# A change to a kernel

A Trainium2 kernel in Tile for eight cores. Each change is traced through the code before it is run; then its result is given, and at the end why.

## The inputs

From the reference program:

~~~python
kernel_name = 'mk_sandwich_d1_jaxref_r4_9d0476'
~~~

The reference program's inputs, by name, type and shape, before any split over the cores:

~~~text
L0_attn_x: bfloat16 [4, 1024, 256]
L0_attn_W_dq: bfloat16 [64, 256]
L0_attn_W_uq: bfloat16 [256, 64]
L0_attn_W_dkv: bfloat16 [64, 256]
L0_attn_W_uk: bfloat16 [256, 64]
L0_attn_W_uv: bfloat16 [256, 64]
L0_attn_W_o: bfloat16 [256, 256]
L0_ffn_Wg: bfloat16 [256, 8]
L0_ffn_gamma: bfloat16 [8, 256]
L0_ffn_beta: bfloat16 [8, 256]
L0_ffn_W1: bfloat16 [8, 256, 1024]
L0_ffn_b1: bfloat16 [8, 1024]
L0_ffn_W2: bfloat16 [8, 1024, 256]
L0_ffn_b2: bfloat16 [8, 256]
~~~

## The kernel

This version passes the check below.

~~~python
import itertools
import numpy as np
import ml_dtypes
import concourse.bass as bass
from concourse import mybir
F32 = mybir.dt.float32
BF16 = mybir.dt.bfloat16
F16 = mybir.dt.float16
ALU = mybir.AluOpType
ACTF = mybir.ActivationFunctionType
AX = mybir.AxisListType
def input_shard_spec():
    return {"L0_attn_x": (("core_a", "core_b"), None, None)}
def kernel(tc, ins, outs):
    nc = tc.nc
    out = outs[0]
    x = ins["L0_attn_x"]
    NE, D, FF = 8, 256, 1024
    C = 112
    p_idx = np.arange(128)
    ident_np = np.eye(128, dtype=np.float32).astype(ml_dtypes.bfloat16)
    blk_np = np.repeat((p_idx[:, None] // 16 == np.arange(8)[None, :])[:, :, None], 128, axis=2)
    blk_np = blk_np.reshape(128, 1024).astype(np.float16)
    dm = np.zeros((2, 128, 64), np.float32)
    for hh in range(2):
        dm[hh] = np.where(p_idx[:, None] <= 2 * np.arange(64)[None, :] + hh, 0.0, -60000.0)
    dm_np = dm.astype(np.float16)
    tri_np = (p_idx[:, None] < p_idx[None, :]).astype(np.float32)
    pack_np = np.concatenate(
        [tri_np, np.ones((128, 128)), np.tile(np.arange(1, C + 1)[None, :], (128, 1))],
        axis=1,
    ).astype(ml_dtypes.bfloat16)
    dmq_np = np.zeros((2, 128, 1792), np.float32)
    for hh in range(2):
        dmq_np[hh] = np.where(np.arange(1792)[None, :] - 768 <= 2 * p_idx[:, None] + hh, 0.0, -1e30)
    dmq_d = nc.inline_tensor(dmq_np.astype(ml_dtypes.bfloat16), name="c_dmq")
    id_d = nc.inline_tensor(ident_np, name="c_id")
    pack_d = nc.inline_tensor(pack_np, name="c_pack")
    blk_d = nc.inline_tensor(blk_np, name="c_blk")
    dm_d = nc.inline_tensor(dm_np, name="c_dm")
    half = nc.sync.partition_id() % 2
    half_pe = nc.tensor.partition_id() % 2
    with tc.block(schedule_with_timeline_sim=True):
        with (
            tc.sbuf_pool(name="const", bufs=1) as cp,
            tc.sbuf_pool(name="work", bufs=2) as wp,
            tc.sbuf_pool(name="prob", bufs=4) as pp,
            tc.psum_pool(name="ps_s", bufs=2) as ps_s,
            tc.psum_pool(name="ps_o", bufs=1) as ps_o,
            tc.psum_pool(name="ps_m", bufs=1) as ps_m,
            tc.psum_pool(name="ps_f", bufs=2) as ps_f,
        ):
            x_sb = cp.tile([128, 8, 256], BF16, name="x_sb")
            x_own = cp.tile([128, 4, 256], BF16, name="x_own")
            xv = x[0].rearrange("(t p) c -> p t c", p=128)
            nc.sync.dma_start(out=x_sb[:, 0:2, :], in_=xv[:, 0:2, :])
            wdq = cp.tile([64, 256], BF16, name="wdq")
            wdkv = cp.tile([64, 256], BF16, name="wdkv")
            wuq = cp.tile([128, 2, 64], BF16, name="wuq")
            wuk = cp.tile([128, 2, 64], BF16, name="wuk")
            wuv = cp.tile([128, 2, 64], BF16, name="wuv")
            wo = cp.tile([128, 2, 256], BF16, name="wo")
            ident_t = cp.tile([128, 128], BF16, name="ident")
            ident = ident_t[:]
            pack = cp.tile([128, 256 + C], BF16, name="pack")
            tri = pack[:, 0:128]
            ones = pack[:, 128:256]
            iota1 = pack[:, 256 : 256 + C]
            nc.scalar.dma_start(out=ident, in_=id_d[:])
            nc.scalar.dma_start(out=wdkv[:], in_=ins["L0_attn_W_dkv"][:])
            nc.sync.dma_start(out=wdq[:], in_=ins["L0_attn_W_dq"][:])
            nc.scalar.dma_start(out=wuq[:], in_=ins["L0_attn_W_uq"][:].rearrange("(a p) l -> p a l", p=128))
            nc.sync.dma_start(out=wuk[:], in_=ins["L0_attn_W_uk"][:].rearrange("(a p) l -> p a l", p=128))
            blk = cp.tile([128, 8, 128], F16, name="blk")
            nc.scalar.dma_start(out=blk[:], in_=blk_d[:].rearrange("p (i q) -> p i q", i=8))
            nc.sync.dma_start(out=x_sb[:, 2:4, :], in_=xv[:, 2:4, :])
            dmask = cp.tile([128, 64], F16, name="dmask")
            nc.sync.dma_start(out=dmask[:], in_=dm_d[bass.ds(half, 1), :, :].squeeze(0))
            nc.scalar.dma_start(out=wuv[:], in_=ins["L0_attn_W_uv"][:].rearrange("(a p) l -> p a l", p=128))
            nc.scalar.dma_start(out=wo[:], in_=ins["L0_attn_W_o"][:].rearrange("(a p) l -> p a l", p=128))
            nc.sync.dma_start(out=x_sb[:, 4:8, :], in_=xv[:, 4:8, :])
            xo = x[0].rearrange("(j p h) c -> h p j c", p=128, h=2)
            nc.sync.dma_start(out=x_own[:], in_=xo[bass.ds(half, 1), :, :, :].squeeze(0))
            nc.sync.dma_start(out=pack[:], in_=pack_d[:])
            nhalf = cp.tile([128, 8], F32, name="nhalf")
            nc.gpsimd.memset(nhalf[:], -0.5)
            warm = cp.tile([128, 1], F32, name="warm")
            nc.scalar.activation(warm[:], nhalf[:, 0:1], ACTF.Exp)
            wg = cp.tile([128, 2, 8], BF16, name="wg")
            nc.sync.dma_start(out=wg[:], in_=ins["L0_ffn_Wg"][:].rearrange("(a p) e -> p a e", p=128))
            vecs = cp.tile([128, 128], BF16, name="vecs")
            nc.gpsimd.memset(vecs[:], 0.0)
            nc.sync.dma_start(out=vecs[0:16, :], in_=ins["L0_ffn_gamma"][:].rearrange("e (a p) -> (e a) p", p=128))
            nc.sync.dma_start(out=vecs[16:32, :], in_=ins["L0_ffn_beta"][:].rearrange("e (a p) -> (e a) p", p=128))
            nc.sync.dma_start(out=vecs[32:96, :], in_=ins["L0_ffn_b1"][:].rearrange("e (a p) -> (e a) p", p=128))
            nc.sync.dma_start(out=vecs[96:112, :], in_=ins["L0_ffn_b2"][:].rearrange("e (a p) -> (e a) p", p=128))
            w1 = cp.tile([128, NE, 2, FF], BF16, name="w1")
            w2 = cp.tile([128, NE, 8, D], BF16, name="w2")
            for e in range(NE):
                nc.sync.dma_start(out=w1[:, e], in_=ins["L0_ffn_W1"][e].rearrange("(a p) f -> p a f", p=128))
                nc.sync.dma_start(out=w2[:, e], in_=ins["L0_ffn_W2"][e].rearrange("(a p) d -> p a d", p=128))
            ident16 = cp.tile([128, 128], F16, name="ident16")
            nc.scalar.copy(ident16[:], ident)
            v_aug = cp.tile([128, 8, 16, 17], BF16, name="v_aug")
            nc.gpsimd.memset(v_aug[:, :, :, 16:17], 1.0)
            def rpow(dst, src, eps):
                n = src.shape[-1]
                t = wp.tile([128, 8], F32, name="rp_t")
                nc.vector.tensor_scalar(t[:, 0:n], src, eps, None, ALU.add)
                nc.gpsimd.tensor_tensor(dst, t[:, 0:n], nhalf[:, 0:n], ALU.pow)
            wT = cp.tile([128, 2, 128], BF16, name="wT")
            pw = ps_f.tile([128, 2, 128], BF16, tag="f")
            for a in range(2):
                nc.tensor.transpose(pw[:, a, 0:64], wdq[:, a * 128 : (a + 1) * 128], ident[0:64, 0:64])
                nc.tensor.transpose(pw[:, a, 64:128], wdkv[:, a * 128 : (a + 1) * 128], ident[0:64, 0:64])
            nc.scalar.copy(wT[:], pw[:])
            wuqT = cp.tile([64, 2, 128], BF16, name="wuqT")
            pu = ps_f.tile([64, 2, 128], BF16, tag="f")
            for a in range(2):
                nc.tensor.transpose(pu[:, a, :], wuq[:, a, :], ident)
            nc.scalar.copy(wuqT[:], pu[:])
            z16 = cp.tile([64, 64], F16, name="z16")
            pz = ps_m.tile([64, 64], F32, tag="m")
            for a in range(2):
                nc.tensor.matmul(pz[:], lhsT=wuq[:, a, :], rhs=wuk[:, a, :], start=(a == 0), stop=(a == 1))
            nc.scalar.copy(z16[:], pz[:])
            mk = cp.tile([64, 256], F16, name="mk")
            pm = ps_f.tile([64, 256], F32, tag="f")
            nc.tensor.matmul(pm[:], lhsT=z16[:], rhs=wdq[:], start=True, stop=True)
            nc.scalar.copy(mk[:], pm[:])
            woT = cp.tile([128, 2, 256], BF16, name="woT")
            veff = cp.tile([64, 256], F16, name="veff")
            def prep_veff():
                pwo = ps_f.tile([128, 2, 256], BF16, tag="f")
                for a in range(2):
                    for b in range(2):
                        nc.tensor.transpose(pwo[:, a, b * 128 : (b + 1) * 128], wo[:, b, a * 128 : (a + 1) * 128], ident)
                nc.scalar.copy(woT[:], pwo[:])
                pv = ps_m.tile([64, 256], F32, tag="m")
                for a in range(2):
                    nc.tensor.matmul(pv[:], lhsT=wuv[:, a, :], rhs=woT[:, a, :], start=(a == 0), stop=(a == 1))
                nc.scalar.copy(veff[:], pv[:])
            vecT = cp.tile([128, 112], F32, name="vecT")
            b1T = cp.tile([128, 64], BF16, name="b1T")
            gbT = cp.tile([128, 2, 2, 8], F32, name="gbT")
            nb1 = cp.tile([128, 64], F32, name="nb1")
            def prep_vecs():
                pvt = ps_f.tile([128, 128], BF16, tag="f")
                nc.tensor.transpose(pvt[:], vecs[:], ident)
                nc.vector.tensor_copy(vecT[:], pvt[:, 0:112])
                nc.vector.tensor_copy(b1T[:], pvt[:, 32:96])
                nc.gpsimd.tensor_copy(gbT[:], vecT[:, 0:32].rearrange("p (n e a) -> p n a e", n=2, a=2))
                nc.gpsimd.tensor_scalar(nb1[:], vecT[:, 32:96], -1.0, 0.0, ALU.mult, ALU.add)
            kT = cp.tile([128, 2, 1024], F16, name="kT")
            qm_all = cp.tile([128, 4, 2, 8, 128], F16, name="qm_all")
            def prep(j):
                on_act = nc.scalar.copy
                on_dve = nc.vector.tensor_copy
                early = on_act if j < 2 else on_dve
                h = wp.tile([128, 2, 256], F16, name="h")
                mv = wp.tile([128, 2, 2], F32, name="mv")
                rs = wp.tile([128, 2], F32, name="rs")
                for u in range(2):
                    st = wp.tile([128, 6], F32, name="st")
                    nc.vector.bn_stats(out=st[:], in_=x_sb[:, 2 * j + u, :])
                    nc.vector.bn_aggr(out=mv[:, u, :], in_=st[:])
                rpow(rs[:], mv[:, :, 1], 1e-5)
                if j == 0:
                    for u in range(2):
                        nc.vector.tensor_scalar(
                            h[:, u, :], x_sb[:, 2 * j + u, :], mv[:, u, 0:1], rs[:, u : u + 1], ALU.subtract, ALU.mult
                        )
                else:
                    nmr = wp.tile([128, 2], F32, name="nmr")
                    nc.vector.scalar_tensor_tensor(nmr[:], mv[:, :, 0], -1.0, rs[:], ALU.mult, ALU.mult)
                    for u in range(2):
                        nc.gpsimd.tensor_scalar(
                            h[:, u, :], x_sb[:, 2 * j + u, :], rs[:, u : u + 1], nmr[:, u : u + 1], ALU.mult, ALU.add
                        )
                ph = ps_f.tile([128, 2, 256], F16, tag="f")
                for u in range(2):
                    for a in range(2):
                        nc.tensor.transpose(
                            ph[:, a, u * 128 : (u + 1) * 128], h[:, u, a * 128 : (a + 1) * 128], ident16[:]
                        )
                hT = wp.tile([128, 2, 256], F16, name="hT")
                on_dve(hT[:], ph[:])
                pc = ps_f.tile([64, 256], F32, tag="f")
                for a in range(2):
                    nc.tensor.matmul(pc[:], lhsT=wT[:, a, 64:128], rhs=hT[:, a, :], start=(a == 0), stop=(a == 1))
                pa = ps_m.tile([64, 128], F32, tag="m")
                for a in range(2):
                    own = hT[:, a, :].rearrange("p (q h) -> p q h", h=2)[:, :, bass.ds(half_pe, 1)]
                    nc.tensor.matmul(
                        pa[:], lhsT=wT[:, a, 0:64], rhs=own.rearrange("p q h -> p (q h)"), start=(a == 0), stop=(a == 1)
                    )
                ca = wp.tile([64, 256], F16, name="ca")
                on_dve(ca[:], pc[:])
                aq = wp.tile([64, 128], F16, name="aq")
                early(aq[:], pa[:])
                pq = ps_f.tile([128, 2, 128], F32, tag="f")
                for g in range(2):
                    nc.tensor.matmul(pq[:, g, :], lhsT=wuqT[:, g, :], rhs=aq[:], start=True, stop=True)
                pk = ps_f.tile([128, 2, 256], F32, tag="f")
                for g in range(2):
                    nc.tensor.matmul(pk[:, g, :], lhsT=mk[:, g * 128 : (g + 1) * 128], rhs=ca[:], start=True, stop=True)
                qT = wp.tile([128, 2, 128], F16, name="qT")
                on_dve(qT[:], pq[:])
                early(kT[:, 0, j * 256 : (j + 1) * 256], pk[:, 0, :])
                qm = qm_all[:, j]
                for g in range(2):
                    eng = nc.gpsimd if (j > 1 or (j == 1 and g == 1)) else nc.vector
                    eng.tensor_tensor(
                        qm[:, g], qT[:, g, :].unsqueeze(1).to_broadcast([128, 8, 128]), blk[:], ALU.mult
                    )
                    if g == 0:
                        early(kT[:, 1, j * 256 : (j + 1) * 256], pk[:, 1, :])
                if j == 0:
                    prep_veff()
                pvv = ps_m.tile([128, 2, 256], F32, tag="m")
                for u in range(2):
                    nc.tensor.matmul(pvv[:, u, :], lhsT=ca[:, u * 128 : (u + 1) * 128], rhs=veff[:], start=True, stop=True)
                on_act(v_aug[:, 2 * j : 2 * j + 2, :, 0:16], pvv[:].rearrange("p u (h d) -> p u h d", d=16))
            pend = [cp.tile([128, 16, 128], BF16, name=f"pend{i}") for i in range(2)]
            def attention(j, hook=None):
                qm = qm_all[:, j]
                o = ps_o.tile([128, 16, 17], F32, name="o")
                first = [True]
                chunks = [(kb, g) for kb in range(2 * j + 1) for g in range(2)] + [(2 * j + 1, None)]
                def scores(kb, g):
                    s = ps_s.tile([128, 2, 512], F32, name="s")
                    end = g is None
                    masked = kb >= 2 * j
                    for n in range(2):
                        gg = n if end else g
                        rhs = qm[:, gg, :, 64:128] if end else qm[:, gg, 4 * n : 4 * n + 4, :]
                        nc.tensor.matmul(
                            s[:, n, :],
                            lhsT=kT[:, gg, kb * 128 : (kb + 1) * 128],
                            rhs=rhs,
                            start=True,
                            stop=not masked,
                        )
                        if masked:
                            nh = 8 if end else 4
                            dst = s[:, n, :].rearrange("p (i q) -> p i q", i=nh)[:, :, 0:64]
                            nc.tensor.matmul(
                                dst,
                                lhsT=ident16[:],
                                rhs=dmask[:].unsqueeze(1).to_broadcast([128, nh, 64]),
                                start=False,
                                stop=True,
                            )
                    if not end:
                        p = pp.tile([128, 8, 128], BF16, name="p")
                        nc.scalar.activation(
                            p[:], s[:].rearrange("p a (i q) -> p (a i) q", q=128), ACTF.Exp, scale=0.25
                        )
                    else:
                        p = pend[j % 2]
                        nc.scalar.activation(
                            p[:, :, 64:128], s[:].rearrange("p a (i q) -> p (a i) q", q=64), ACTF.Exp, scale=0.25
                        )
                    return p
                def pvmm(kb, g, p, last):
                    heads = range(16) if g is None else range(8 * g, 8 * g + 8)
                    for n, hd in enumerate(heads):
                        nc.tensor.matmul(
                            o[:, hd, :],
                            lhsT=p[:, n, :],
                            rhs=v_aug[:, kb, hd, :],
                            start=first[0],
                            stop=last,
                            skip_group_check=True,
                        )
                        first[0] = False
                prev = None
                for c in chunks:
                    p = scores(*c)
                    if prev is not None:
                        pvmm(*prev, False)
                    if hook is not None:
                        hook()
                    prev = (*c, p)
                pvmm(*prev, True)
                return o
            x1 = cp.tile([128, 4, 256], F32, name="x1")
            sh = cp.tile([128, 4], F32, name="sh")
            xf = cp.tile([128, 4, 256], F32, name="xf")
            xh = cp.tile([128, 4, 256], F16, name="xh")
            cw16 = cp.tile([128, 4, 8], F16, name="cw16")
            mask = cp.tile([128, 4, 8], BF16, name="mask")
            oh = cp.tile([128, 4, NE, C], BF16, name="oh")
            iota8 = cp.tile([128, 8], F32, name="iota8")
            nc.gpsimd.iota(iota8[:], pattern=[[1, 8]], base=0, channel_multiplier=0, allow_small_or_imprecise_dtypes=True)
            rl_all = cp.tile([128, 4, 16], F32, name="rl_all")
            pos_all = cp.tile([128, 4, 8], BF16, name="pos_all")
            etile = cp.tile([128, 1], F32, name="etile")
            nc.gpsimd.memset(etile[:], float(np.e))
            def at(t, j):
                return t[:, j] if isinstance(j, int) else t[:, bass.ds(j, 1)].squeeze(1)
            def post(j, o, fb=None):
                x1j, shj, xoj = at(x1, j), at(sh, j).unsqueeze(1), at(x_own, j)
                if fb is None:
                    rl, xfj, xhj, cwj = rl_all[:, j, :], xf[:, j, :], xh[:, j, :], cw16[:, j, :]
                else:
                    rl, xfj, xhj, cwj = fb
                nc.vector.reciprocal(rl, o[:, :, 16])
                y = wp.tile([128, 16, 16], F32, name="y")
                nc.vector.tensor_tensor(y[:], o[:, :, 0:16], rl.unsqueeze(2).to_broadcast([128, 16, 16]), ALU.mult)
                yf = y[:].rearrange("p h d -> p (h d)")
                st = wp.tile([128, 6], F32, name="st2")
                mv = wp.tile([128, 2], F32, name="mv2")
                rs = wp.tile([128, 1], F32, name="rs2")
                nc.vector.bn_stats(out=st[:], in_=yf)
                nc.vector.bn_aggr(out=mv[:], in_=st[:])
                rpow(rs[:], mv[:, 1:2], 1e-5)
                nc.vector.scalar_tensor_tensor(x1j, yf, rs[:, 0:1], xoj, ALU.mult, ALU.add)
                nc.gpsimd.tensor_tensor(shj, mv[:, 0:1], rs[:], ALU.mult)
                st1 = wp.tile([128, 6], F32, name="st3")
                mv1 = wp.tile([128, 2], F32, name="mv3")
                r1 = wp.tile([128, 1], F32, name="r1")
                nc.vector.bn_stats(out=st1[:], in_=x1j)
                nc.vector.bn_aggr(out=mv1[:], in_=st1[:])
                rpow(r1[:], mv1[:, 1:2], 1e-5)
                nc.vector.tensor_scalar(xfj, x1j, mv1[:, 0:1], r1[:, 0:1], ALU.subtract, ALU.mult)
                vx = wp.tile([128, 1], F32, name="vx")
                nc.vector.tensor_scalar(vx[:], r1[:], r1[:, 0:1], mv1[:, 1:2], ALU.mult, ALU.mult)
                rh = wp.tile([128, 1], F32, name="rh")
                rpow(rh[:], vx[:], 1e-6)
                rinv = wp.tile([128, 1], F32, name="rinv")
                nc.vector.reciprocal(rinv[:], rh[:])
                nc.vector.tensor_scalar(xhj, xfj, rh[:, 0:1], None, ALU.mult)
                px = ps_m.tile([128, 2, 128], F16, tag="m")
                for a in range(2):
                    nc.tensor.transpose(px[:, a, :], xhj[:, a * 128 : (a + 1) * 128], ident16[:])
                xhT = wp.tile([128, 2, 128], F16, name="xhT")
                nc.vector.tensor_copy(xhT[:], px[:])
                pg = ps_m.tile([128, 8], F32, tag="m")
                for a in range(2):
                    nc.tensor.matmul(pg[:], lhsT=xhT[:, a, :], rhs=wg[:, a, :], start=(a == 0), stop=(a == 1))
                top = wp.tile([128, 8], F32, name="top")
                nc.vector.max(out=top[:], in_=pg[:])
                ix = wp.tile([128, 8], mybir.dt.uint32, name="ix")
                nc.vector.max_index(out=ix[:], in_max=top[:], in_values=pg[:])
                ixf = wp.tile([128, 2], F32, name="ixf")
                nc.vector.tensor_copy(ixf[:], ix[:, 0:2])
                dlt = wp.tile([128, 1], F32, name="dlt")
                nc.vector.tensor_scalar(dlt[:], top[:, 1:2], top[:, 0:1], rinv[:, 0:1], ALU.subtract, ALU.mult)
                ex = wp.tile([128, 1], F32, name="ex")
                nc.gpsimd.tensor_tensor(ex[:], etile[:], dlt[:], ALU.pow)
                wts = wp.tile([128, 2], F32, name="wts")
                nc.vector.tensor_scalar(wts[:, 1:2], ex[:], 1.0, None, ALU.add)
                nc.vector.reciprocal(wts[:, 0:1], wts[:, 1:2])
                nc.vector.tensor_tensor(wts[:, 1:2], ex[:], wts[:, 0:1], ALU.mult)
                c1 = wp.tile([128, 8], F32, name="c1")
                nc.vector.tensor_scalar(c1[:], iota8[:], ixf[:, 0:1], wts[:, 0:1], ALU.is_equal, ALU.mult)
                c2 = wp.tile([128, 8], F32, name="c2")
                nc.vector.tensor_scalar(c2[:], iota8[:], ixf[:, 1:2], wts[:, 1:2], ALU.is_equal, ALU.mult)
                nc.vector.tensor_tensor(cwj, c1[:], c2[:], ALU.add)
                if fb is not None:
                    return
                nc.vector.tensor_scalar(mask[:, j, :], cw16[:, j, :], 0.0, None, ALU.is_gt)
                pr = ps_m.tile([128, 8], F32, tag="m")
                nc.tensor.matmul(pr[:], lhsT=tri, rhs=mask[:, j, :], start=True, stop=(j % 2 == 0))
                if j % 2 == 1:
                    nc.tensor.matmul(pr[:], lhsT=ones, rhs=mask[:, j - 1, :], start=False, stop=True)
                pos = pos_all[:, j, :]
                nc.vector.scalar_tensor_tensor(pos, pr[:], 1.0, mask[:, j, :], ALU.add, ALU.mult)
                nc.vector.tensor_tensor(
                    oh[:, j],
                    iota1.unsqueeze(1).to_broadcast([128, NE, C]),
                    pos.unsqueeze(2).to_broadcast([128, NE, C]),
                    ALU.is_equal,
                )
            b2p = cp.tile([8, 256], F16, name="b2p")
            def prep_b2():
                pb = ps_f.tile([128, 2, 8], F32, tag="f")
                for e in range(NE):
                    for a in range(2):
                        for f in range(8):
                            nc.tensor.matmul(
                                pb[:, a, e : e + 1],
                                lhsT=w2[:, e, f, a * 128 : (a + 1) * 128],
                                rhs=b1T[:, 8 * e + f : 8 * e + f + 1],
                                start=(f == 0),
                                stop=(f == 7),
                            )
                    yield
                bt = wp.tile([128, 2, 8], F16, name="bt")
                nc.vector.tensor_tensor(bt[:], pb[:], vecT[:, 96:112].rearrange("p (e a) -> p a e", a=2), ALU.add)
                pbt = ps_m.tile([8, 256], F16, tag="m")
                for a in range(2):
                    nc.tensor.transpose(pbt[:, a * 128 : (a + 1) * 128], bt[:, a, :], ident16[:])
                nc.vector.tensor_copy(b2p[:], pbt[:])
                yield
            acc = cp.tile([128, 4, 256], F32, name="acc")
            outb = cp.tile([128, 4, 256], BF16, name="outb")
            def ffn(j0, late):
                tiles = (j0, j0 + 1)
                def evac_copy(dst, src):
                    if late:
                        nc.scalar.copy(dst, src)
                    else:
                        nc.vector.tensor_copy(dst, src)
                xn = wp.tile([128, 2, NE, C], BF16, name="xn", bufs=1)
                for hf in range(2):
                    for a in range(2):
                        px = ps_f.tile([128, 4, C], F32, tag="f")
                        for n, j in enumerate(tiles):
                            nc.tensor.matmul(
                                px[:],
                                lhsT=xh[:, j, a * 128 : (a + 1) * 128],
                                rhs=oh[:, j, 4 * hf : 4 * hf + 4, :],
                                start=(n == 0),
                                stop=(n == 1),
                            )
                        if late and hf == 1:
                            for i in range(4):
                                e = 4 * hf + i
                                ga = vecT[:, 2 * e + a : 2 * e + a + 1]
                                be = vecT[:, 16 + 2 * e + a : 17 + 2 * e + a]
                                nc.scalar.activation(xn[:, a, e, :], px[:, i, :], ACTF.Identity, bias=be, scale=ga)
                        else:
                            gb = [
                                gbT[:, n, a, 4 * hf : 4 * hf + 4].unsqueeze(2).to_broadcast([128, 4, C])
                                for n in range(2)
                            ]
                            xg = wp.tile([128, 4, C], F32, name="xg")
                            nc.vector.tensor_tensor(xg[:], px[:], gb[0], ALU.mult)
                            nc.gpsimd.tensor_tensor(xn[:, a, 4 * hf : 4 * hf + 4, :], xg[:], gb[1], ALU.add)
                        yield
                oht = wp.tile([128, 2, NE, 128], BF16, name="oht", bufs=1)
                cwT = wp.tile([8, 2, 128], F16, name="cwT")
                pws = ps_f.tile([128, 8], F32, tag="f")
                for e in range(NE):
                    for n, j in enumerate(tiles):
                        nc.tensor.matmul(
                            pws[0:C, e : e + 1], lhsT=oh[:, j, e, :], rhs=cw16[:, j, e : e + 1], start=(n == 0), stop=(n == 1)
                        )
                wsl = wp.tile([128, 8], F32, name="wsl")
                nc.vector.tensor_copy(wsl[0:C, :], pws[0:C, :])
                for n, j in enumerate(tiles):
                    pt = ps_f.tile([128, NE, 128], BF16, tag="f")
                    for e in range(NE):
                        nc.tensor.transpose(pt[0:C, e, :], oh[:, j, e, :], ident)
                    evac_copy(oht[0:C, n], pt[0:C])
                    pct = ps_m.tile([8, 128], F16, tag="m")
                    nc.tensor.transpose(pct[:], cw16[:, j, :], ident16[:])
                    evac_copy(cwT[:, n, :], pct[:])
                    yield
                eo = wp.tile([128, NE, 256], BF16, name="eo", bufs=1)
                def mm1(e):
                    hT = wp.tile([128, 8, C], BF16, name="hT_ffn", bufs=3)
                    if late or e > 0:
                        pl = ps_s.tile([128, 2, 512], F32, name="s")
                        halves = [pl[:, hf, 0 : 4 * C].rearrange("p (f c) -> p f c", c=C) for hf in range(2)]
                    else:
                        halves = [None, None]
                    for hf in range(2):
                        ph = halves[hf]
                        if ph is None:
                            pht = ps_f.tile([128, 4, C], F32, tag="f")
                            ph = pht[:]
                        for i in range(4):
                            f = 4 * hf + i
                            for a in range(2):
                                nc.tensor.matmul(
                                    ph[:, i, :],
                                    lhsT=w1[:, e, a, f * 128 : (f + 1) * 128],
                                    rhs=xn[:, a, e, :],
                                    start=(a == 0),
                                    stop=(a == 1),
                                )
                        nc.vector.tensor_tensor(
                            hT[:, 4 * hf : 4 * hf + 4, :],
                            ph,
                            nb1[:, 8 * e + 4 * hf : 8 * e + 4 * hf + 4].unsqueeze(2).to_broadcast([128, 4, C]),
                            ALU.max,
                        )
                    return hT
                def mm2(e, hT):
                    po = ps_f.tile([128, 256], F32, tag="f")
                    for f in range(8):
                        nc.tensor.matmul(
                            po[0:C, :], lhsT=hT[:, f, :], rhs=w2[:, e, f, :], start=(f == 0), stop=(f == 7)
                        )
                    nc.scalar.activation(eo[0:C, e, :], po[0:C, :], ACTF.Copy, scale=wsl[0:C, e : e + 1])
                hT = mm1(0)
                for e in range(NE):
                    nxt = mm1(e + 1) if e + 1 < NE else None
                    yield
                    mm2(e, hT)
                    hT = nxt
                    yield
                for n, j in enumerate(tiles):
                    py = ps_f.tile([128, 256], F32, tag="f")
                    nc.tensor.matmul(py[:], lhsT=cwT[:, n, :], rhs=b2p[:], start=True, stop=False)
                    for e in range(NE):
                        nc.tensor.matmul(
                            py[:], lhsT=oht[0:C, n, e, :], rhs=eo[0:C, e, :], start=False, stop=(e == NE - 1)
                        )
                    nc.vector.tensor_tensor(acc[:, j, :], py[:], xf[:, j, :], ALU.add)
                    yield
            LO, HI = 2.0**-100, 2.0**110
            flag = cp.tile([128, 1], mybir.dt.int32, name="flag")
            acc_fb = cp.tile([128, 2, 256], F32, name="acc_fb")
            def guard():
                ok = wp.tile([128, 96], BF16, name="ok", bufs=1)
                t = wp.tile([128, 64], F32, name="ok_t", bufs=1)
                rl = rl_all[:].rearrange("p j h -> p (j h)")
                nc.vector.tensor_scalar(t[:], rl, 1.0 / HI, None, ALU.is_ge)
                nc.vector.scalar_tensor_tensor(ok[:, 0:64], rl, 1.0 / LO, t[:], ALU.is_le, ALU.mult)
                nc.vector.tensor_scalar(
                    ok[:, 64:96], pos_all[:].rearrange("p j e -> p (j e)"), float(C), None, ALU.is_le
                )
                red = wp.tile([128, 1], BF16, name="ok_red", bufs=1)
                nc.vector.tensor_reduce(red[:], ok[:], AX.X, ALU.min)
                pf = ps_m.tile([128, 1], F32, tag="m")
                nc.tensor.matmul(pf[:], lhsT=ones, rhs=red[:], start=True, stop=True)
                nc.vector.tensor_scalar(flag[:], pf[:], 127.5, None, ALU.is_lt)
                return nc.values_load(flag[0:1, 0:1], min_val=0, max_val=1)
            def fallback():
                dmq = oh[:, 0:2].rearrange("p j e c -> p (j e c)")
                nc.sync.dma_start(out=dmq, in_=dmq_d[bass.ds(half, 1), :, :].squeeze(0))
                sm = x_sb[:].rearrange("p t c -> p (t c)").bitcast(F32)
                p = blk[:].rearrange("p i q -> p (i q)").bitcast(BF16)
                hTf = pend[0][:].rearrange("p (f b) c -> p f (b c)", b=2)[:, :, 0:128]
                qf = qm_all[:].rearrange("p j g i q -> p (j g i) q")
                oS = wp.tile([128, 16, 17], F32, name="oS", bufs=1)
                with tc.For_i(0, 4, 1) as j:
                    with tc.For_i(0, 8, 1) as i:
                        for g in range(2):
                            s = ps_s.tile([128, 1024], F32, name="s")
                            for c0 in (0, 512):
                                nc.tensor.matmul(
                                    s[:, c0 : c0 + 512],
                                    lhsT=qf[:, bass.ds(j * 16 + (g * 8 + i), 1), :].squeeze(1),
                                    rhs=kT[:, g, c0 : c0 + 512],
                                    start=True,
                                    stop=True,
                                )
                            nc.vector.tensor_tensor(sm, s[:], dmq[:, bass.ds(768 - j * 256, 1024)], ALU.add)
                            mx = wp.tile([128, 1], F32, name="mx_fb")
                            nc.vector.tensor_reduce(mx[:], sm, AX.X, ALU.max)
                            nmx = wp.tile([128, 1], F32, name="nmx_fb")
                            nc.vector.tensor_scalar(nmx[:], mx[:], -0.25, None, ALU.mult)
                            nc.scalar.activation(p, sm, ACTF.Exp, bias=nmx[:, 0:1], scale=0.25)
                            ppt = ps_f.tile([128, 8, 128], BF16, tag="f")
                            for b in range(8):
                                nc.tensor.transpose(ppt[:, b, :], p[:, b * 128 : (b + 1) * 128], ident)
                            pT = pp.tile([128, 8, 128], BF16, name="p")
                            nc.vector.tensor_copy(pT[:], ppt[:])
                            oh_ps = ps_m.tile([128, 17], F32, tag="m")
                            for b in range(8):
                                nc.tensor.matmul(
                                    oh_ps[:],
                                    lhsT=pT[:, b, :],
                                    rhs=v_aug[:, b, bass.ds(g * 8 + i, 1), :].squeeze(1),
                                    start=(b == 0),
                                    stop=(b == 7),
                                )
                            nc.vector.tensor_copy(oS[:, bass.ds(g * 8 + i, 1), :].squeeze(1), oh_ps[:])
                    rl = wp.tile([128, 16], F32, name="rl_fb")
                    xff = wp.tile([128, 256], F32, name="fin")
                    xhf = wp.tile([128, 256], F16, name="xh_fb")
                    cwb = wp.tile([128, 8], F16, name="cw_fb")
                    post(j, oS, (rl[:], xff[:], xhf[:], cwb[:]))
                    cwf = wp.tile([128, 8], F32, name="cwf_fb", bufs=1)
                    nc.vector.tensor_copy(cwf[:], cwb[:])
                    pct = ps_m.tile([8, 128], F16, tag="m")
                    nc.tensor.transpose(pct[:], cwb[:], ident16[:])
                    ct = wp.tile([8, 128], F16, name="ct_fb")
                    nc.vector.tensor_copy(ct[:], pct[:])
                    py = ps_f.tile([128, 256], F32, tag="f")
                    nc.tensor.matmul(py[:], lhsT=ct[:], rhs=b2p[:], start=True, stop=True)
                    nc.vector.tensor_tensor(at(acc, j), py[:], xff[:], ALU.add)
                    px = ps_m.tile([128, 2, 128], F16, tag="m")
                    for a in range(2):
                        nc.tensor.transpose(px[:, a, :], xhf[:, a * 128 : (a + 1) * 128], ident16[:])
                    xhT = wp.tile([128, 2, 128], F16, name="xhT")
                    nc.vector.tensor_copy(xhT[:], px[:])
                    with tc.For_i(0, NE, 1) as e:
                        xnf = wp.tile([128, 2, 128], BF16, name="xnf")
                        for a in range(2):
                            ga = vecT[:, bass.ds(2 * e + a, 1)]
                            be = vecT[:, bass.ds(16 + 2 * e + a, 1)]
                            nc.vector.tensor_scalar(xnf[:, a, :], xhT[:, a, :], ga, be, ALU.mult, ALU.add)
                        w1e = w1[:].rearrange("p e a f -> p (e a) f")
                        w2e = w2[:].rearrange("p e f d -> p (e f) d")
                        for f in range(8):
                            ph = ps_f.tile([128, 128], F32, tag="f")
                            for a in range(2):
                                nc.tensor.matmul(
                                    ph[:],
                                    lhsT=w1e[:, bass.ds(2 * e + a, 1), f * 128 : (f + 1) * 128].squeeze(1),
                                    rhs=xnf[:, a, :],
                                    start=(a == 0),
                                    stop=(a == 1),
                                )
                            nc.vector.tensor_scalar(hTf[:, f, :], ph[:], nb1[:, bass.ds(8 * e + f, 1)], None, ALU.max)
                        po = ps_f.tile([128, 256], F32, tag="f")
                        for f in range(8):
                            nc.tensor.matmul(
                                po[:],
                                lhsT=hTf[:, f, :],
                                rhs=w2e[:, bass.ds(8 * e + f, 1), :].squeeze(1),
                                start=(f == 0),
                                stop=(f == 7),
                            )
                        nc.vector.scalar_tensor_tensor(
                            at(acc, j), po[:], cwf[:, bass.ds(e, 1)], at(acc, j), ALU.mult, ALU.add
                        )
                nc.vector.tensor_copy(acc_fb[:], acc[:, 2:4, :])
            def final(j):
                if j >= 2:
                    nc.vector.copy_predicated(
                        out=acc[:, j, :], mask=flag[:].to_broadcast([128, 256]), data=acc_fb[:, j - 2, :]
                    )
                st = wp.tile([128, 6], F32, name="st4")
                mv = wp.tile([128, 2], F32, name="mv4")
                rs = wp.tile([128, 1], F32, name="rs4")
                nc.vector.bn_stats(out=st[:], in_=acc[:, j, :])
                nc.vector.bn_aggr(out=mv[:], in_=st[:])
                rpow(rs[:], mv[:, 1:2], 1e-5)
                t = wp.tile([128, 256], F32, name="fin")
                nc.vector.scalar_tensor_tensor(t[:], acc[:, j, :], rs[:, 0:1], x1[:, j, :], ALU.mult, ALU.add)
                cst = wp.tile([128, 1], F32, name="cst")
                nc.vector.scalar_tensor_tensor(cst[:], mv[:, 0:1], rs[:, 0:1], sh[:, j : j + 1], ALU.mult, ALU.add)
                nc.vector.tensor_scalar(outb[:, j, :], t[:], cst[:, 0:1], None, ALU.subtract)
            ev_tiles = {}
            def exchange(j, n):
                every = cp.tile([128, 8, n * 256], BF16, name=f"every{j}")
                with tc.collective(replica_groups=[list(range(8))], shared_outs=[every[:]], sems=1) as cc:
                    (recv,) = cc.sems
                    cc.remote_dma_broadcast_einops(
                        every[:],
                        outb[:, j : j + n, :].rearrange("p j c -> p (j c)"),
                        remote_sem=recv,
                        repeat="R p f -> S p R f",
                    )
                    cc.wait_inc(recv, 16, acquire=[every[:]])
                ev = every[:].rearrange("p (b h) c -> p b (h c)", h=2)
                ov = out.rearrange("b (j p h) c -> j p b (h c)", p=128, h=2)
                eng = nc.sync if j % 2 == 0 else nc.scalar
                eng.dma_start(out=ov[j], in_=ev)
            prep(0)
            for t in pend:
                nc.gpsimd.memset(t[:, :, 0:64], 0.0)
            prep(1)
            o = attention(0)
            prep(2)
            prep(3)
            post(0, o)
            o = attention(1)
            prep_vecs()
            post(1, o)
            nc.gpsimd.memset(acc_fb[:], 0.0)
            o2 = attention(2)
            post(2, o2)
            o3 = attention(3)
            with tc.high_priority():
                post(3, o3)
                bad = guard()
            for _ in itertools.chain(prep_b2(), ffn(0, False)):
                pass
            late = ffn(2, True)
            for _ in range(5):
                next(late)
            with tc.If(bad):
                fallback()
            final(0)
            final(1)
            exchange(0, 1)
            exchange(1, 1)
            for _ in late:
                pass
            final(2)
            exchange(2, 1)
            final(3)
            exchange(3, 1)
~~~

## The check

Each version is built for the chip and then run in the instruction-level simulator with its race detector on. The run must end, and the outputs must be finite and agree with the reference within bounds. A version can fail by a data race, a semaphore race, a deadlock, NaN or inf, wrong values, a read of memory that it has not written, or a refusal by the build. The simulator fills memory that was never written with NaN and refuses most reads of bytes that still belong to an earlier tile. Tile gives a tile its slot at its first write; tiles of one tag take their slots in the order in which the code first writes them, while other ready work may be reordered; a deadlock over slots is found when the kernel is built.

## Change 1, to the kernel above

~~~diff
--- before.py
+++ after.py
@@ -295,6 +295,9 @@
             nc.gpsimd.iota(iota8[:], pattern=[[1, 8]], base=0, channel_multiplier=0, allow_small_or_imprecise_dtypes=True)
             rl_all = cp.tile([128, 4, 16], F32, name="rl_all")
             pos_all = cp.tile([128, 4, 8], BF16, name="pos_all")
+            ehalf = cp.tile([128, 3], F32, name="ehalf")
+            nc.gpsimd.memset(ehalf[:, 0:2], -0.5)
+            nc.gpsimd.memset(ehalf[:, 2:3], 0.5)
             etile = cp.tile([128, 1], F32, name="etile")
             nc.gpsimd.memset(etile[:], float(np.e))
             def at(t, j):
@@ -319,18 +322,22 @@
                 nc.gpsimd.tensor_tensor(shj, mv[:, 0:1], rs[:], ALU.mult)
                 st1 = wp.tile([128, 6], F32, name="st3")
                 mv1 = wp.tile([128, 2], F32, name="mv3")
-                r1 = wp.tile([128, 1], F32, name="r1")
                 nc.vector.bn_stats(out=st1[:], in_=x1j)
                 nc.vector.bn_aggr(out=mv1[:], in_=st1[:])
-                rpow(r1[:], mv1[:, 1:2], 1e-5)
-                nc.vector.tensor_scalar(xfj, x1j, mv1[:, 0:1], r1[:, 0:1], ALU.subtract, ALU.mult)
-                vx = wp.tile([128, 1], F32, name="vx")
-                nc.vector.tensor_scalar(vx[:], r1[:], r1[:, 0:1], mv1[:, 1:2], ALU.mult, ALU.mult)
-                rh = wp.tile([128, 1], F32, name="rh")
-                rpow(rh[:], vx[:], 1e-6)
+                vv = wp.tile([128, 3], F32, name="vv")
+                pw3 = wp.tile([128, 3], F32, name="pw3")
+                nc.vector.tensor_scalar(
+                    vv[:, 1:3], mv1[:, 1:2].to_broadcast([128, 2]), 1.0 + 1e-6, 1e-11, ALU.mult, ALU.add
+                )
+                nc.vector.tensor_scalar(vv[:, 0:1], mv1[:, 1:2], 1e-5, None, ALU.add)
+                nc.gpsimd.tensor_tensor(pw3[:], vv[:], ehalf[:], ALU.pow)
+                r1 = pw3[:, 0:1]
+                nc.vector.tensor_scalar(xhj, x1j, mv1[:, 0:1], pw3[:, 1:2], ALU.subtract, ALU.mult)
                 rinv = wp.tile([128, 1], F32, name="rinv")
-                nc.vector.reciprocal(rinv[:], rh[:])
-                nc.vector.tensor_scalar(xhj, xfj, rh[:, 0:1], None, ALU.mult)
+                nc.vector.tensor_tensor(rinv[:], r1, pw3[:, 2:3], ALU.mult)
+                nmr = wp.tile([128, 1], F32, name="nmr1")
+                nc.vector.scalar_tensor_tensor(nmr[:], mv1[:, 0:1], -1.0, r1, ALU.mult, ALU.mult)
+                nc.gpsimd.tensor_scalar(xfj, x1j, r1, nmr[:, 0:1], ALU.mult, ALU.add)
                 px = ps_m.tile([128, 2, 128], F16, tag="m")
                 for a in range(2):
                     nc.tensor.transpose(px[:, a, :], xhj[:, a * 128 : (a + 1) * 128], ident16[:])
@@ -345,34 +352,43 @@
                 nc.vector.max_index(out=ix[:], in_max=top[:], in_values=pg[:])
                 ixf = wp.tile([128, 2], F32, name="ixf")
                 nc.vector.tensor_copy(ixf[:], ix[:, 0:2])
-                dlt = wp.tile([128, 1], F32, name="dlt")
-                nc.vector.tensor_scalar(dlt[:], top[:, 1:2], top[:, 0:1], rinv[:, 0:1], ALU.subtract, ALU.mult)
-                ex = wp.tile([128, 1], F32, name="ex")
-                nc.gpsimd.tensor_tensor(ex[:], etile[:], dlt[:], ALU.pow)
-                wts = wp.tile([128, 2], F32, name="wts")
-                nc.vector.tensor_scalar(wts[:, 1:2], ex[:], 1.0, None, ALU.add)
-                nc.vector.reciprocal(wts[:, 0:1], wts[:, 1:2])
-                nc.vector.tensor_tensor(wts[:, 1:2], ex[:], wts[:, 0:1], ALU.mult)
-                c1 = wp.tile([128, 8], F32, name="c1")
-                nc.vector.tensor_scalar(c1[:], iota8[:], ixf[:, 0:1], wts[:, 0:1], ALU.is_equal, ALU.mult)
-                c2 = wp.tile([128, 8], F32, name="c2")
-                nc.vector.tensor_scalar(c2[:], iota8[:], ixf[:, 1:2], wts[:, 1:2], ALU.is_equal, ALU.mult)
-                nc.vector.tensor_tensor(cwj, c1[:], c2[:], ALU.add)
+                m1 = wp.tile([128, 8], F32, name="m1")
+                nc.vector.tensor_scalar(m1[:], iota8[:], ixf[:, 0:1], None, ALU.is_equal)
+                if fb is None:
+                    msk = mask[:, j, :]
+                else:
+                    msk_t = wp.tile([128, 8], BF16, name="msk_fb")
+                    msk = msk_t[:]
+                nc.vector.scalar_tensor_tensor(msk, iota8[:], ixf[:, 1:2], m1[:], ALU.is_equal, ALU.add)
+                def weights():
+                    dlt = wp.tile([128, 1], F32, name="dlt")
+                    nc.vector.tensor_scalar(dlt[:], top[:, 1:2], top[:, 0:1], rinv[:, 0:1], ALU.subtract, ALU.mult)
+                    ex = wp.tile([128, 1], F32, name="ex")
+                    nc.gpsimd.tensor_tensor(ex[:], etile[:], dlt[:], ALU.pow)
+                    wts = wp.tile([128, 2], F32, name="wts")
+                    nc.vector.tensor_scalar(wts[:, 1:2], ex[:], 1.0, None, ALU.add)
+                    nc.vector.reciprocal(wts[:, 0:1], wts[:, 1:2])
+                    nc.vector.tensor_tensor(wts[:, 1:2], ex[:], wts[:, 0:1], ALU.mult)
+                    m2 = wp.tile([128, 8], F32, name="m2")
+                    nc.vector.tensor_scalar(m2[:], iota8[:], ixf[:, 1:2], wts[:, 1:2], ALU.is_equal, ALU.mult)
+                    nc.vector.scalar_tensor_tensor(cwj, m1[:], wts[:, 0:1], m2[:], ALU.mult, ALU.add)
                 if fb is not None:
+                    weights()
                     return
-                nc.vector.tensor_scalar(mask[:, j, :], cw16[:, j, :], 0.0, None, ALU.is_gt)
                 pr = ps_m.tile([128, 8], F32, tag="m")
                 nc.tensor.matmul(pr[:], lhsT=tri, rhs=mask[:, j, :], start=True, stop=(j % 2 == 0))
                 if j % 2 == 1:
                     nc.tensor.matmul(pr[:], lhsT=ones, rhs=mask[:, j - 1, :], start=False, stop=True)
                 pos = pos_all[:, j, :]
                 nc.vector.scalar_tensor_tensor(pos, pr[:], 1.0, mask[:, j, :], ALU.add, ALU.mult)
-                nc.vector.tensor_tensor(
-                    oh[:, j],
-                    iota1.unsqueeze(1).to_broadcast([128, NE, C]),
-                    pos.unsqueeze(2).to_broadcast([128, NE, C]),
-                    ALU.is_equal,
-                )
+                for n in range(2):
+                    nc.vector.tensor_tensor(
+                        oh[:, j, 4 * n : 4 * n + 4],
+                        iota1.unsqueeze(1).to_broadcast([128, 4, C]),
+                        pos[:, 4 * n : 4 * n + 4].unsqueeze(2).to_broadcast([128, 4, C]),
+                        ALU.is_equal,
+                    )
+                weights()
             b2p = cp.tile([8, 256], F16, name="b2p")
             def prep_b2():
                 pb = ps_f.tile([128, 2, 8], F32, tag="f")
@@ -389,7 +405,7 @@
                     yield
                 bt = wp.tile([128, 2, 8], F16, name="bt")
                 nc.vector.tensor_tensor(bt[:], pb[:], vecT[:, 96:112].rearrange("p (e a) -> p a e", a=2), ALU.add)
-                pbt = ps_m.tile([8, 256], F16, tag="m")
+                pbt = ps_f.tile([8, 256], F16, tag="f")
                 for a in range(2):
                     nc.tensor.transpose(pbt[:, a * 128 : (a + 1) * 128], bt[:, a, :], ident16[:])
                 nc.vector.tensor_copy(b2p[:], pbt[:])
@@ -445,7 +461,7 @@
                     for e in range(NE):
                         nc.tensor.transpose(pt[0:C, e, :], oh[:, j, e, :], ident)
                     evac_copy(oht[0:C, n], pt[0:C])
-                    pct = ps_m.tile([8, 128], F16, tag="m")
+                    pct = ps_f.tile([8, 128], F16, tag="f")
                     nc.tensor.transpose(pct[:], cw16[:, j, :], ident16[:])
                     evac_copy(cwT[:, n, :], pct[:])
                     yield
@@ -662,11 +678,15 @@
             with tc.high_priority():
                 post(3, o3)
                 bad = guard()
-            for _ in itertools.chain(prep_b2(), ffn(0, False)):
+            for _ in prep_b2():
                 pass
-            late = ffn(2, True)
-            for _ in range(5):
+            early, late = ffn(0, False), ffn(2, True)
+            for _ in range(22):
+                next(early)
+            for _ in range(4):
                 next(late)
+            for _ in early:
+                pass
             with tc.If(bad):
                 fallback()
             final(0)
~~~

### Trace

1. Hunks in order.
 - New const tile `ehalf` [128,3]: columns 0:2 are -0.5, column 2 is 0.5.
 - `post`, normalisation: `vv`, `pw3` and `nmr1` replace `r1`, `vx` and `rh`. `xhj` comes straight from `x1j`; `xfj` moves to GpSimd.
 - `post`, gate: mask built from indices (`m1`, `msk`); weights moved into `weights()`, called after `oh`; `oh` written in two halves.
 - `prep_b2`: `pbt` moves from `ps_m` tag "m" to `ps_f` tag "f".
 - `ffn`: `pct` moves the same way.
 - Driver: `prep_b2` drained, then 22 steps of `early`, 4 steps of `late`, the rest of `early`, then the `If`.

2. `ehalf`. `memset(ehalf[:, 0:2], -0.5)` and `memset(ehalf[:, 2:3], 0.5)` cover all three columns, in a `bufs=1` pool, before any `post` is traced. The `pow` that reads it is also on GpSimd, and Tile tracks that dependency. Every byte is written.

3. Does the new algebra match? Let v be the variance. The old r1 is (v+1e-5)^-0.5, vx is v/(v+1e-5), and rh is (vx+1e-6)^-0.5. So r1·rh = [v + 1e-6(v+1e-5)]^-0.5 = [v(1+1e-6) + 1e-11]^-0.5. The new `vv[:, 1:3]` is v·(1+1e-6)+1e-11, and `pw3[:, 1:2]` raises it to -0.5, giving the factor for `xhj`. The old rinv is 1/rh = r1·sqrt(v(1+1e-6)+1e-11). The new one is `r1` times `pw3[:, 2:3]`, whose exponent is 0.5. These are identical apart from fp32 rounding.

4. Are the operands defined and legal? `vv` gets columns 1:3 and then 0:1 before `pow` reads all three. `mv1[:, 1:2].to_broadcast([128, 2])` is a step-0 read. `r1 = pw3[:, 0:1]` is already an access pattern, and later uses drop the brackets accordingly (`r1, pw3[:, 2:3]`). `nmr` is (mean·-1)·r1, so `xfj` = x1·r1 - mean·r1, the old value. The GpSimd `tensor_scalar` with two [128,1] F32 scalars touches SBUF only. All these inputs start at partition 0, so the Trainium skill's VectorE warning about two SBUF inputs starting in different quadrants does not apply.

5. Does anything read `xfj` before GpSimd writes it? Its readers are the `acc` add in `ffn` and `xff[:]` in `fallback`, both traced later and ordered by Tile. The px transposes read `xhj`, now written by VectorE directly from `x1j`. No old name survives: `rh`, `vx`, `c1` and `c2` have no remaining reader.

6. Mask. `m1` = (iota8 == ixf0), and `msk` = (iota8 == ixf1) + m1, giving 0 or 1 for distinct indices, exact in BF16. The old mask was cw > 0. Could they differ? Only where the second weight rounds to zero in F16; the new mask then reserves a slot with weight zero, which adds nothing. Extra slots count in `pos_all`, and `guard` tests `pos_all` against C and sends any overflow to `fallback`. Values hold.

7. `weights()`. `m2` = (iota8 == ixf1)·w1, and `cwj` = m1·w0 + m2, equal to c1 + c2. It reads `top`, `ixf`, `rinv` and `m1`, all SBUF tiles from the same call. `pg` is last read by `max_index`, before `pr` takes the single "m" slot, so that slot frees as before. With `fb` set, `weights()` runs before `return`, so `cwb` is written. `msk_fb` is written and never read; its release hangs only on its writer.

8. `oh` halves: n=0 writes experts 0:4 and n=1 writes 4:8, with `pos[:, 4 * n : 4 * n + 4]` broadcast over C=112. Coverage is complete.

9. Could wp tags deadlock? `m1`, `rinv`, `ixf` and `top` now live until `weights()` ends in the same call, with two buffers and first writes in code order. Nothing inside `weights()` waits on a later `post`. In `high_priority`, post(3) would need slots from post(1), whose readers all precede it. No cycle appears.

10. PSUM tag "f", two slots. In `prep_b2`, `pb` stays live until `bt` and `pbt` takes the other slot; each is one bank or less. In `ffn`, `pws` frees after `wsl`, `pt` frees after its `evac_copy`, and `pct` frees after its own copy. At n=1 the second `pt` waits for an older tile whose reader is already issued. `pt` is 8·128·2 = 2048 bytes, one bank. The total is ps_s 4, ps_o 1, ps_m 1, ps_f 2, which is 8 banks as before.

11. Yield counts. `ffn` yields 4 in the xn loops, 2 in the oht loop, 16 over eight experts, and 2 in the py loop: 24. Step 22 stops after mm2(7). No `StopIteration` arises from 22 or 4 calls of `next`.

12. Does `late` overwrite tiles that `early` still needs? `xn` has `bufs=1`; early's last read is mm1(7), traced in the trip e=6, before late's first write. After four steps late stands at its fourth yield, before `oht`, `cwT` and `wsl`. The remaining early trips read `cwT`, `oht`, `eo` and `b2p`, none of them replaced yet. Both `py` tiles use "f", and late's four `px` tiles have their readers traced before them. Late's later `oht` and `eo` come after those reads.

13. Across the `If`: late's `xn` stays live, and `fallback` uses another tag, `xnf`. It overwrites `oh[:, 0:2]`, whose last readers in `early` are traced earlier; late reads `oh[:, 2:4]`. `acc[:, 0:2]` is written by early before `fallback` may replace it. Late then fills `acc[:, 2:4]`, and `final` puts `acc_fb` back under `flag`. The order is preserved.

14. Names: `early` in the driver is an outer variable, while `prep` has its own local `early`, so there is no clash. SBUF growth is a few small tiles.

15. Weighing: no fault was found. The riskiest new access is late's write of the single-buffer `xn` while early is unfinished; `for _ in range(22):` closes it, since all eight mm1 calls precede it, and stopping late at 4 keeps `oht` untouched. A small remaining risk is top-2 selection shifting by fp32 rounding, and builder rules not printed. The forecast is that it passes.

Verdict before the run: it passes the check (chance of passing: 89 in 100).

### Result

The version passed the check.

## Why change 1 passed

A near version deadlocked:

~~~text
concourse.bass_interp.DeadlockException: Deadlock detected!
Tile oht_1715 (needed by I-1745, InstTensorCopy from kernel.py::419) is waiting for a slot of tag 'oht' (without tag= or offset=, a tile's tag is its name) of pool 'work' (bufs=1); all of that tag's slots are held by oht_1399.
Tile pct_1759 (needed by I-1760, InstMatmult from kernel.py::465) is waiting for a slot of tag 'f' of pool 'ps_f' (bufs=2); all of that tag's slots are held by pt_1736, pt_1749.
If the tiles on a line above must be live at the same time, raise bufs= for their tag or give some of them another tag.
[cut]
~~~

From that version to this one:

~~~diff
--- before.py
+++ after.py
@@ -684,5 +684,5 @@
             for _ in range(22):
                 next(early)
-            for _ in range(6):
+            for _ in range(4):
                 next(late)
             for _ in early:
~~~

The place most likely to break is the driver: `late` starts while `early` has yet to emit its two `py` groups, and both use `oht`, which has `bufs=1`.

Twenty-two steps carry `early` past its 4 + 2 + 16 yields. Its `oht` must stay live, because the `py` matmuls still to come read `oht[0:C, n, e, :]`. With `for _ in range(4):`, `late` stops at its fourth yield, having written `xn` but not yet `oht`.

The near version let `late` take six steps, so it traced both trips of its `oht` loop before those `py` matmuls. The message shows the late `oht_1715` waiting for `oht_1399`. It also shows `pct_1759` waiting for tag 'f', whose two slots are held by `pt_1736` and `pt_1749`. Those `pt` tiles can be freed only by copies into the late `oht`. The early `py` comes later in tag 'f', behind `pct_1759`, and only its matmuls can release `oht_1399`. That closes the cycle; the part played by `py` is read from the code, as the printed message is cut.

The deciding rule is stated with the check: tiles of one tag are first written in code order. At four steps `py` comes before the late `pt`, so there is no cycle. Five steps are not run.

`xn`, also `bufs=1`, is safe because `mm1(7)` is traced in the trip e=6, before the late `xn` is written.

On a chip. No chip run of this version is shown, and a pass in the simulator leaves that open.

The trace in hindsight. The forecast was right. Step 12 decided it: it placed `late` before `oht` after four steps, and step 15 repeated that stopping there "keeps `oht` untouched". The recounts hold: 4 + 2 + 16 + 2 = 24 yields, and 4 + 1 + 1 + 2 = 8 banks. Step 10 did not trace how 'f' and `oht` would lock together; the near version's message, with the place of `py` read from the code, supplies that. The pass settles the doubts step 15 left open, top-2 selection under fp32 rounding and builder rules, for this run's inputs and build only. No deciding step rested on left-out lines.

To carry over. When two generators that share tile tags are interleaved, check at each stopping point which single-buffer tiles the paused one must still read, and whether the other would take PSUM slots that those reads need first.
